# A change to a kernel

A Trainium2 kernel in Tile for eight cores. Each change is traced through the code before it is run; then its result is given, and at the end why.

## The inputs

From the reference program:

~~~python
kernel_name = 'mk_adaln_d1_jaxref_r2_3463e7'
~~~

The reference program's inputs, by name, type and shape, before any split over the cores:

~~~text
L0_attn_x: bfloat16 [4, 2048, 512]
L0_attn_Wq: bfloat16 [512, 512]
L0_attn_bq: bfloat16 [512]
L0_attn_Wk: bfloat16 [512, 512]
L0_attn_bk: bfloat16 [512]
L0_attn_Wv: bfloat16 [512, 512]
L0_attn_bv: bfloat16 [512]
L0_attn_Wo: bfloat16 [512, 512]
L0_attn_bo: bfloat16 [512]
L0_ffn_Wg: bfloat16 [512, 16]
L0_ffn_bg: bfloat16 [16]
L0_ffn_W1: bfloat16 [16, 512, 2048]
L0_ffn_b1: bfloat16 [16, 2048]
L0_ffn_W2: bfloat16 [16, 2048, 512]
L0_ffn_b2: bfloat16 [16, 512]
L0_c: bfloat16 [4, 512]
L0_wmod: bfloat16 [512, 3072]
~~~

## The kernel

This version passes the check below.

~~~python
import concourse.bass as bass
from concourse import mybir
from concourse.bass import IndirectOffsetOnAxis
BF = mybir.dt.bfloat16
F32 = mybir.dt.float32
I32 = mybir.dt.int32
U32 = mybir.dt.uint32
ALU = mybir.AluOpType
ACTF = mybir.ActivationFunctionType
AX = mybir.AxisListType
GROUPS = [list(range(8))]
ROW = 259
SCALE = 1.0 / 32 ** 0.5
EPS = 1e-5
ALL = ("core_a", "core_b", "hbm")
def input_shard_spec():
    return {
        "L0_wmod": (None, ALL),
        "L0_attn_Wk": (None, ALL),
        "L0_attn_Wo": (ALL, None),
        "L0_ffn_W1": (ALL, None, None),
        "L0_ffn_b1": (ALL, None),
        "L0_ffn_W2": (ALL, None, None),
        "L0_ffn_b2": (ALL, None),
    }
def kernel(tc, ins, outs):
    nc = tc.nc
    V, S, G, T, SY = nc.vector, nc.scalar, nc.gpsimd, nc.tensor, nc.sync
    x4 = ins["L0_attn_x"]
    xflat = x4.rearrange("b l d -> (b l) d")
    out = outs[0].rearrange("b l d -> (b l) d")
    pid = nc.partition_id()
    xg = nc.dram_tensor("xg", [8192, ROW], I32)
    def after(later, earlier, why):
        tc.add_manual_dep(
            later.ins, earlier.ins.name,
            mybir.DependencyInfo(mybir.DependencyClass.Sync, mybir.DependencyReason.DATA), reason=why)
    with (
        tc.sbuf_pool(name="const", bufs=1) as cp,
        tc.sbuf_pool(name="wts", bufs=1) as wp,
        tc.psum_pool(name="ps", bufs=1) as ps,
    ):
        att = tc.sbuf_pool(name="att", bufs=2)
        kp = att.__enter__()
        S.preload_act_table_set("natural_log_exp_and_others")
        def early(shape, dt, name):
            return kp.tile(shape, dt, name=name, bufs=1)
        def tp_ps(shape, dt=BF):
            return ps.tile(shape, dt, name="tp", tag="tp", bufs=2)
        def mm_ps(shape, dt=F32):
            return ps.tile(shape, dt, name="mm", tag="mm", bufs=3)
        def sm_ps(shape, dt=F32):
            return ps.tile(shape, dt, name="sm", tag="sm", bufs=2)
        def load(eng, shape, name, src, dt=BF, pool=None):
            t = early(shape, dt, name) if pool is None else pool.tile(shape, dt, name=name)
            eng.dma_start(out=t[:], in_=src)
            return t
        c_sb = load(SY, [4, 512], "c_sb", ins["L0_c"][:, :])
        wm = load(S, [128, 4, 384], "wm", ins["L0_wmod"].rearrange("(t p) f -> p t f", p=128))
        vr = early([40, 128], BF, "vr")
        SY.dma_start(out=vr[32:36, :], in_=ins["L0_attn_bq"].rearrange("(t p) -> t p", p=128))
        SY.dma_start(out=vr[36:40, :], in_=ins["L0_attn_bv"].rearrange("(t p) -> t p", p=128))
        SY.dma_start(out=vr[0:32, :], in_=ins["L0_ffn_b1"].rearrange("e (t p) -> (e t) p", p=128))
        Wko = load(S, [128, 4, 64], "Wko", ins["L0_attn_Wk"].rearrange("(t p) d -> p t d", p=128))
        Wq = load(S, [128, 4, 512], "Wq", ins["L0_attn_Wq"].rearrange("(t p) d -> p t d", p=128))
        Woo = load(SY, [64, 512], "Woo", ins["L0_attn_Wo"][:, :])
        xt = early([128, 8, 512], BF, "xt")
        xv = xflat.rearrange("(j k p) d -> p j k d", k=8, p=128)
        def load_x(lo, hi, dep=None):
            d = SY.dma_start(out=xt[:, lo:hi, :], in_=xv[:, lo:hi, bass.ds(pid, 1), :])
            if dep is not None:
                after(d, dep, "the second half comes behind the modulation")
        load_x(0, 2)
        S_sb = load(SY, [64, 512], "S_sb", x4.rearrange("b (n s) d -> (b n) s d", s=128)[:, 0, :])
        Wv = load(SY, [128, 4, 512], "Wv", ins["L0_attn_Wv"].rearrange("(t p) d -> p t d", p=128))
        load_x(2, 4)
        bo4 = early([4, 512], BF, "bo4")
        Wg = cp.tile([128, 4, 16], BF, name="Wg")
        bg4 = early([4, 16], BF, "bg4")
        b2r = cp.tile([1, 2, 512], BF, name="b2r")
        def late_loads(dep):
            load_x(4, 8, dep)
            SY.dma_start(out=bo4[:], in_=ins["L0_attn_bo"].rearrange("(o d) -> o d", o=1).to_broadcast([4, 512]))
            SY.dma_start(out=Wg[:], in_=ins["L0_ffn_Wg"].rearrange("(t p) e -> p t e", p=128))
            SY.dma_start(out=bg4[:], in_=ins["L0_ffn_bg"].rearrange("(o d) -> o d", o=1).to_broadcast([4, 16]))
            SY.dma_start(out=b2r[:], in_=ins["L0_ffn_b2"].rearrange("(o e) d -> o e d", o=1))
        W1s = [wp.tile([128, 4, 2048], BF, name="W1_%d" % e, bufs=1) for e in range(2)]
        W2s = [wp.tile([128, 16, 512], BF, name="W2_%d" % e, bufs=1) for e in range(2)]
        def load_w1(e, dep):
            for t in range(4):
                d = SY.dma_start(out=W1s[e][:, t, :], in_=ins["L0_ffn_W1"][e, t * 128:(t + 1) * 128, :])
                after(d, dep, "weights come behind the attention's loads")
        def load_w2(e, dep):
            for t in range(4):
                d = SY.dma_start(
                    out=W2s[e][:, t * 4:(t + 1) * 4, :],
                    in_=ins["L0_ffn_W2"][e, t * 512:(t + 1) * 512, :].rearrange("(t p) d -> p t d", p=128))
                after(d, dep, "weights come behind the attention's loads")
        def band(t, pat, lo, width, cm):
            G.affine_select(out=t, in_=t, pattern=pat, compare_op=ALU.is_ge, fill=0.0, base=lo, channel_multiplier=cm)
            G.affine_select(out=t, in_=t, pattern=[[-st, n] for st, n in pat], compare_op=ALU.is_ge, fill=0.0,
                            base=width - 1 - lo, channel_multiplier=-cm)
        ident = cp.tile([128, 128], BF, name="ident")
        identf = cp.tile([128, 128], F32, name="identf")
        with tc.high_priority():
            for one in (ident, identf):
                G.memset(one[:], 1.0)
                G.affine_select(out=one[:], in_=one[:], pattern=[[-1, 128]], compare_op=ALU.is_equal,
                                fill=0.0, base=0, channel_multiplier=1)
        warm = early([128, 512], BF, "warm")
        V.memset(warm[:], 0.0)
        wps = ps.tile([128, 512], F32, name="warmps", tag="ix", bufs=1)
        for i in range(6):
            T.matmul(wps[:], lhsT=warm[:, 0:128], rhs=warm[:], start=True, stop=True)
        triu = cp.tile([128, 128], BF, name="triu")
        G.memset(triu[:], 1.0)
        G.affine_select(out=triu[:], in_=triu[:], pattern=[[1, 128]], compare_op=ALU.is_gt,
                        fill=0.0, base=0, channel_multiplier=-1)
        ones = cp.tile([128, 128], BF, name="ones")
        G.memset(ones[:], 1.0)
        epsb = cp.tile([128, 1], F32, name="epsb")
        G.memset(epsb[:], EPS)
        zer = cp.tile([128, 64], F32, name="zer")
        G.memset(zer[:], 0.0)
        iota_i = cp.tile([128, 128], I32, name="iota_i")
        G.iota(iota_i[:], pattern=[[1, 128]], base=0, channel_multiplier=0)
        selT = cp.tile([4, 4, 128], BF, name="selT")
        G.tensor_copy(selT[:], ident[0:4, 0:4].unsqueeze(2).to_broadcast([4, 4, 128]))
        bsel = cp.tile([4, 64], BF, name="bsel")
        G.memset(bsel[:], 1.0)
        band(bsel[:], [[1, 64]], 0, 16, -16)
        moff = cp.tile([4, 64], BF, name="moff")
        G.tensor_scalar(moff[:], bsel[:], -1.0, 1e30, op0=ALU.add, op1=ALU.mult)
        pid2 = cp.tile([128, 2], I32, name="pid2")
        V.tensor_copy(pid2[:], iota_i[:, bass.ds(pid * 2, 2)])
        own = cp.tile([64, 8, 1], BF, name="own")
        V.tensor_copy(own[:], ident[0:64, 0:64].rearrange("p (j k) -> p j k", k=8)[:, :, bass.ds(pid, 1)])
        selh = cp.tile([64, 8, 128], BF, name="selh")
        prow_i = cp.tile([128, 1], I32, name="prow_i")
        G.iota(prow_i[:], pattern=[[0, 1]], base=1, channel_multiplier=1)
        prow = cp.tile([128, 1], F32, name="prow")
        G.tensor_copy(prow[:], prow_i[:])
        blkf = cp.tile([128, 64], BF, name="blkf")
        G.tensor_copy(blkf[:], iota_i[:, 0:64])
        shift = cp.tile([32, 4, 128], BF, name="shift")
        G.memset(shift[:], 1.0)
        G.affine_select(out=shift[:], in_=shift[:], pattern=[[-32, 4], [1, 128]], compare_op=ALU.is_equal,
                        fill=0.0, base=0, channel_multiplier=-1)
        ET = mybir.EngineType
        order = tc.manual_schedule(engines={ET.PE, ET.DVE, ET.Activation, ET.Pool})
        order.__enter__()
        def rstd_of(dst, var, n, P=128):
            lnv = kp.tile([P, n], F32, name="lnv%d" % n, bufs=4)
            S.activation(lnv[:], var, ACTF.Ln, bias=epsb[0:P, :])
            S.activation(dst, lnv[:], ACTF.Exp, scale=-0.5)
        Mb = early([128, 8, 5, 64], BF, "Mb")
        Nb = early([128, 8, 5, 64], BF, "Nb")
        Mloc = early([128, 5, 64], BF, "Mloc")
        Nloc = early([128, 5, 64], BF, "Nloc")
        G.memset(Mloc[:, 4, :], 0.0)
        G.memset(Nloc[:, 4, :], 0.0)
        mod = early([4, 8, 384], F32, "mod")
        mymod = early([4, 384], F32, "mymod")
        cc0 = tc.collective(replica_groups=GROUPS, shared_outs=[mod[:], Mb[:], Nb[:]], sems=3)
        cc = cc0.__enter__()
        modf = mod[:].rearrange("p a b -> p (a b)")
        def mrow(i):
            return modf[:, i * 512:(i + 1) * 512]
        cps0 = sm_ps([128, 4, 4], BF)
        for t in range(4):
            T.transpose(cps0[:, t, :], c_sb[:, t * 128:(t + 1) * 128], ident[0:4, 0:4])
        es = early([128, 4, 4], F32, "es")
        S.activation(es[:], cps0[:], ACTF.Exp, scale=-1.0)
        V.tensor_scalar(es[:], es[:], 1.0, None, op0=ALU.add)
        V.reciprocal(es[:], es[:])
        sT = early([128, 4, 4], F32, "sT")
        V.tensor_tensor(sT[:], es[:], cps0[:], op=ALU.mult)
        shi = early([128, 4, 4], BF, "shi")
        V.tensor_copy(shi[:], sT[:])
        slo = early([128, 4, 4], BF, "slo")
        V.tensor_tensor(slo[:], sT[:], shi[:], op=ALU.subtract)
        vps = tp_ps([128, 40])
        T.transpose(vps[:], vr[:], ident[0:40, 0:40])
        vcol = cp.tile([128, 40], F32, name="vcol")
        S.copy(vcol[:], vps[:])
        b4 = cp.tile([128, 8, 4], BF, name="b4")
        V.tensor_copy(b4[:], vcol[:, 32:40].unsqueeze(2).to_broadcast([128, 8, 4]))
        mps = mm_ps([4, 384])
        for i, st in enumerate((shi, slo)):
            for t in range(4):
                T.matmul(mps[:], lhsT=st[:, t, :], rhs=wm[:, t, :], start=(i == 0 and t == 0), stop=(i == 1 and t == 3))
        S.copy(mymod[:], mps[:])
        inc_mod = cc.remote_dma_broadcast_einops(mod[:], mymod[:], remote_sem=cc.sems[0], repeat="R p f -> S p R f")
        def product(dst, full, own, bias, loc, sem):
            p = mm_ps([128, 5, 64])
            for it in range(4):
                for et in range(4):
                    T.matmul(p[:, it, :], lhsT=full[:, et, it * 128:(it + 1) * 128], rhs=own[:, et, :], start=et == 0, stop=et == 3)
            for et in range(4):
                T.matmul(p[0:4, 4, :], lhsT=b4[:, bias + et, :], rhs=own[:, et, :], start=et == 0, stop=et == 3)
            S.copy(loc[:, 0:4, :], p[:, 0:4, :])
            last = S.copy(loc[0:4, 4, :], p[0:4, 4, :])
            return cc.remote_dma_broadcast_einops(
                dst[:].rearrange("p r a b -> p r (a b)"), loc[:].rearrange("p a b -> p (a b)"),
                remote_sem=sem, repeat="R p f -> S p R f"), last
        inc_m, _ = product(Mb, Wq, Wko, 0, Mloc, cc.sems[1])
        wop = tp_ps([128, 4, 64])
        for et in range(4):
            T.transpose(wop[:, et, :], Woo[:, et * 128:(et + 1) * 128], ident[0:64, 0:64])
        WoTo = early([128, 4, 64], BF, "WoTo")
        mvs = early([128, 8, 2], F32, "mvs")
        rs1 = early([128, 8], F32, "rs1")
        xhs = {}
        hT = early([128, 4, 8, 128], BF, "hT")
        def ln1_stats(j):
            st = kp.tile([128, 6], F32, name="st", bufs=4)
            V.bn_stats(st[:], xt[:, j, :])
            V.bn_aggr(mvs[:, j, :], st[:])
        def ln1_xh(j, eng):
            xhs[j] = kp.tile([128, 512], BF, name="xh", bufs=6)
            eng.tensor_scalar(xhs[j][:], xt[:, j, :], mvs[:, j, 0:1], rs1[:, j:j + 1], op0=ALU.subtract, op1=ALU.mult)
        def ln1_t(j):
            p = tp_ps([128, 4, 128])
            for t in range(4):
                T.transpose(p[:, t, :], xhs[j][:, t * 128:(t + 1) * 128], ident[:])
            return p
        def ln1_h(j, eng, p=None):
            b = j // 2
            p = ln1_t(j) if p is None else p
            for t in range(4):
                sc, bi = ca1[:, t, b:b + 1], cols[:, 0, t, b:b + 1]
                if eng is S or (eng is None and t < 2):
                    S.activation(hT[:, t, j, :], p[:, t, :], ACTF.Identity, bias=bi, scale=sc)
                else:
                    V.tensor_scalar(hT[:, t, j, :], p[:, t, :], sc, bi, op0=ALU.mult, op1=ALU.add)
        cols = cp.tile([128, 4, 4, 4], F32, name="cols")
        ca1 = cp.tile([128, 4, 4], F32, name="ca1")
        cb1 = cp.tile([128, 4, 4], F32, name="cb1")
        sbT = cp.tile([128, 4, 4], BF, name="sbT")
        gab = early([4, 512], BF, "gab")
        def mod_cols():
            ps_ = sm_ps([128, 4, 4, 4])
            for k, i in enumerate((0, 1, 3, 4)):
                for t in range(4):
                    T.transpose(ps_[:, k, t, :], modf[:, i * 512 + t * 128:i * 512 + (t + 1) * 128], identf[0:4, 0:4])
            V.tensor_copy(cols[:], ps_[:])
        def pair_rstd(j):
            rstd_of(rs1[:, j:j + 2], mvs[:, j:j + 2, 1], 2)
        ln1_stats(0)
        ln1_stats(1)
        V.tensor_copy(WoTo[:], wop[:])
        stS = kp.tile([64, 6], F32, name="stS")
        V.bn_stats(stS[:], S_sb[:])
        mvS = kp.tile([64, 2], F32, name="mvS")
        V.bn_aggr(mvS[:], stS[:])
        pair_rstd(0)
        rsS = kp.tile([64, 1], F32, name="rsS")
        rstd_of(rsS[:], mvS[:, 1:2], 1, 64)
        ln1_xh(0, V)
        ln1_xh(1, V)
        V.tensor_scalar(S_sb[:], S_sb[:], mvS[:, 0:1], rsS[:], op0=ALU.subtract, op1=ALU.mult)
        inc_n, _ = product(Nb, Wv, WoTo, 4, Nloc, cc.sems[2])
        t0, t1 = ln1_t(0), ln1_t(1)
        ln1_stats(2)
        G.tensor_copy(selh[:], own[:].to_broadcast([64, 8, 128]))
        cc.wait_inc(cc.sems[0], inc_mod, acquire=[mod[:]])
        mod_cols()
        V.tensor_scalar(ca1[:], cols[:, 1, :, :], 1.0, None, op0=ALU.add)
        pS = sm_ps([128, 4, 64], BF)
        for t in range(4):
            T.transpose(pS[:, t, :], S_sb[:, t * 128:(t + 1) * 128], ident[0:64, 0:64])
        ln1_h(0, V, t0)
        ln1_h(1, S, t1)
        hST = early([128, 4, 64], BF, "hST")
        hSf = early([128, 4, 4, 16], F32, "hSf")
        V.tensor_tensor(hSf[:], pS[:].rearrange("p t (b n) -> p t b n", b=4),
                        ca1[:].unsqueeze(3).to_broadcast([128, 4, 4, 16]), op=ALU.mult)
        V.tensor_tensor(hST[:].rearrange("p t (b n) -> p t b n", b=4), hSf[:],
                        cols[:, 0, :, :].unsqueeze(3).to_broadcast([128, 4, 4, 16]), op=ALU.add)
        tab = cp.tile([4, 3, 512], BF, name="tab")
        G.tensor_scalar(tab[:, 0, :], mrow(4), 1.0, None, op0=ALU.add)
        G.tensor_copy(tab[:, 1, :], mrow(3))
        up, dn, ge = (kp.tile([4, 512], F32, name=n, bufs=1) for n in ("gup", "gdn", "gge"))
        G.tensor_scalar(up[:], mrow(5), 0.25, None, op0=ALU.max)
        G.tensor_scalar(dn[:], mrow(5), -0.25, None, op0=ALU.min)
        G.tensor_scalar(ge[:], mrow(5), 0.0, None, op0=ALU.is_ge)
        G.tensor_tensor(up[:], up[:], dn[:], op=ALU.subtract)
        G.tensor_tensor(up[:], up[:], ge[:], op=ALU.mult)
        G.tensor_tensor(tab[:, 2, :], up[:], dn[:], op=ALU.add)
        for i in range(7):
            T.matmul(wps[:], lhsT=warm[:, 0:128], rhs=warm[:], start=True, stop=True)
        cc.wait_inc(cc.sems[1], inc_m, acquire=[Mb[:]])
        M = early([128, 4, 512], BF, "M")
        M4 = M[:].rearrange("p a (r b) -> p a r b", r=8)
        Mv = Mb[:].rearrange("p r a b -> p a r b")
        kbr = early([1, 512], BF, "kbr")
        V.tensor_copy(kbr[:].rearrange("p (r b) -> p r b", r=8), Mb[0:1, :, 4, :])
        S.copy(M4[:, :, 6:8, :], Mv[:, 0:4, 6:8, :])
        got_m = V.tensor_copy(M4[:, :, 0:6, :], Mv[:, 0:4, 0:6, :])
        late_loads(got_m)
        load_w1(0, got_m)
        sg = kp.tile([4, 512], F32, name="sg", bufs=1)
        mg = kp.tile([4, 512], F32, name="mg", bufs=1)
        S.activation(mg[:], mrow(2), ACTF.Abs, scale=2.0)
        kps = sm_ps([128, 4, 2], BF)
        for jt in range(4):
            T.transpose(kps[:, jt, 0:1], kbr[:, jt * 128:(jt + 1) * 128], ident[0:1, 0:1])
        kb = cp.tile([128, 4], F32, name="kb")
        V.tensor_scalar(kb[:], kps[:, :, 0], SCALE, None, op0=ALU.mult)
        qTs = {}
        def q_half(p, b, half, k):
            if half == 0 and k == 0:
                qTs[b] = kp.tile([128, 4, 256], BF, name="qT", bufs=3)
            jt = 2 * half + k
            for it in range(4):
                T.matmul(p[:, k, :], lhsT=M[:, it, jt * 128:(jt + 1) * 128],
                         rhs=hT[:, it, 2 * b:2 * b + 2, :].rearrange("p a s -> p (a s)"), start=it == 0, stop=it == 3)
        def q_out(p, b, half):
            for k in range(2):
                jt = 2 * half + k
                S.activation(qTs[b][:, jt, :], p[:, k, :], ACTF.Identity, bias=kb[:, jt:jt + 1], scale=SCALE)
        def make_q(b, half):
            p = mm_ps([128, 2, 256])
            q_half(p, b, half, 0)
            q_half(p, b, half, 1)
            q_out(p, b, half)
        def softmax_a(sc, P, n, tag):
            nb = kp.tile([P, 1], F32, name="nb" + tag)
            V.tensor_reduce(nb[:], sc, axis=AX.X, op=ALU.max, negate=True)
            sm = kp.tile([P, 1], F32, name="smm" + tag)
            ex = kp.tile([P, n], F32, name="ex" + tag)
            S.activation(ex[:], sc, ACTF.Exp, bias=nb[:], accum_out=sm[:])
            return ex, sm
        def softmax_b(dst, ex, sm):
            V.reciprocal(sm[:], sm[:])
            V.tensor_scalar(dst, ex[:], sm[:], None, op0=ALU.mult)
        qsp = sm_ps([128, 4, 64])
        for jt in range(4):
            for it in range(4):
                T.matmul(qsp[:, jt, :], lhsT=M[:, it, jt * 128:(jt + 1) * 128], rhs=hST[:, it, :], start=it == 0, stop=it == 3)
        ln1_stats(3)
        pair_rstd(2)
        qS = early([128, 4, 64], BF, "qS")
        V.scalar_tensor_tensor(qS[:], qsp[:], SCALE, kb[:].unsqueeze(2).to_broadcast([128, 4, 64]), op0=ALU.mult, op1=ALU.add)
        make_q(0, 0)
        gps = sm_ps([64, 64])
        for it in range(4):
            T.matmul(gps[:], lhsT=qS[:, it, :], rhs=hST[:, it, :], start=it == 0, stop=False)
        T.matmul(gps[:], lhsT=bsel[:], rhs=moff[:], start=False, stop=True)
        ln1_xh(2, V)
        ln1_xh(3, V)
        V.tensor_scalar(sg[:], mrow(2), 0.0, -0.5, op0=ALU.is_ge, op1=ALU.add)
        V.scalar_tensor_tensor(gab[:], mg[:], 0.5, sg[:], op0=ALU.max, op1=ALU.mult)
        ag = early([64, 64], BF, "ag")
        exg, smg = softmax_a(gps[:], 64, 64, "g")
        make_q(0, 1)
        softmax_b(ag[:], exg, smg)
        t2 = ln1_t(2)
        gbcs = []
        def gate_rows(b):
            p = mm_ps([128, 512])
            T.matmul(p[:], lhsT=selT[:, b, :], rhs=gab[:], start=True, stop=True)
            gbc = early([128, 512], BF, "gbc%d" % b)
            if b == 0:
                V.tensor_copy(gbc[:], p[:])
            else:
                S.copy(gbc[:], p[:])
            gbcs.append(gbc)
        t3 = ln1_t(3)
        g8 = mm_ps([64, 512])
        T.matmul(g8[:], lhsT=bsel[:], rhs=gab[:], start=True, stop=True)
        ga8 = early([64, 512], BF, "ga8")
        cc.wait_inc(cc.sems[2], inc_n, acquire=[Nb[:]])
        cc0.__exit__(None, None, None)
        live = [dict() for _ in range(8)]
        def scores(a):
            d = live[a]
            ba, s = divmod(a, 2)
            sc = sm_ps([128, 128])
            for it in range(4):
                T.matmul(sc[:], lhsT=qTs[ba][:, it, s * 128:(s + 1) * 128], rhs=hT[:, it, a, :], start=it == 0, stop=it == 3)
            d["ex"], d["sm"] = softmax_a(sc[:], 128, 128, "a")
        gate_rows(0)
        scores(0)
        rrow = early([4, 512], BF, "rrow")
        V.scalar_tensor_tensor(rrow[:].rearrange("p (r a) -> p r a", r=8), Nb[0:4, :, 4, :], 2.0,
                               bo4[:].rearrange("p (r a) -> p r a", r=8), op0=ALU.mult, op1=ALU.add)
        vsp = mm_ps([64, 512])
        for it in range(4):
            T.matmul(vsp[:], lhsT=hST[:, it, :], rhs=Nb[:, :, it, :], start=it == 0, stop=it == 3)
        S.copy(ga8[:], g8[:])
        agp = sm_ps([64, 64], BF)
        T.transpose(agp[:], ag[:], ident[0:64, 0:64])
        agT = early([64, 64], BF, "agT")
        V.tensor_copy(agT[:], agp[:])
        vS = early([64, 512], BF, "vS")
        S.copy(vS[:], vsp[:])
        ln1_h(2, V, t2)
        ln1_h(3, S, t3)
        R = early([64, 512], BF, "R")
        def head_rows():
            rp8 = mm_ps([64, 512])
            T.matmul(rp8[:], lhsT=bsel[:], rhs=rrow[:], start=True, stop=False)
            T.matmul(rp8[:], lhsT=agT[:], rhs=vS[:], start=False, stop=True)
            V.tensor_tensor(R[:], rp8[:], ga8[:], op=ALU.mult)
        lhi = cp.tile([4, 16], BF, name="lhi")
        llo = cp.tile([4, 16], BF, name="llo")
        WgB = cp.tile([128, 4, 4, 16], BF, name="WgB")
        def second_rows():
            V.tensor_scalar(cb1[:], cols[:, 3, :, :], 1.0, None, op0=ALU.add)
            V.tensor_copy(sbT[:], cols[:, 2, :, :])
            lps = sm_ps([4, 16])
            for it in range(4):
                T.matmul(lps[:], lhsT=sbT[:, it, :], rhs=Wg[:, it, :], start=it == 0, stop=it == 3)
            for b in range(4):
                V.tensor_tensor(WgB[:, b, :, :], Wg[:], cb1[:, :, b:b + 1].to_broadcast([128, 4, 16]), op=ALU.mult)
            lrow = cp.tile([4, 16], F32, name="lrow")
            V.tensor_tensor(lrow[:], lps[:], bg4[:], op=ALU.add)
            V.tensor_copy(lhi[:], lrow[:])
            V.tensor_tensor(llo[:], lrow[:], lhi[:], op=ALU.subtract)
        xr = cp.tile([128, 8, ROW], I32, name="xr")
        Ejs = [cp.tile([128, 8], U32, name="E%d" % j) for j in range(8)]
        mk = cp.tile([128, 2, 64], BF, name="mk")
        cum = cp.tile([128, 2, 65], BF, name="cum")
        G.memset(cum[:], 0.0)
        slots = cp.tile([32, 64], F32, name="slots")
        G.memset(slots[:], 0.0)
        metas = [xr[:, j, 256:259].bitcast(F32) for j in range(8)]
        x1s = [xr[:, j, 0:256].bitcast(BF) for j in range(8)]
        def tick(t):
            a = t if t < 8 else None
            b = t - 1 if 0 <= t - 1 < 8 else None
            c = t - 2 if 0 <= t - 2 < 8 else None
            e = t + 4 if t < 4 else None
            if a is not None:
                d = live[a]
                ba = a // 2
                if a > 0:
                    scores(a)
            if c is not None:
                xh2T = kp.tile([128, 4, 128], BF, name="xh2T")
                p = tp_ps([128, 4, 128])
                for q in range(4):
                    T.transpose(p[:, q, :], live[c]["xh2"][:, q * 128:(q + 1) * 128], ident[:])
                S.copy(xh2T[:], p[:])
            if t in ROUTES:
                route_mask(*ROUTES[t])
            if b is not None:
                st = kp.tile([128, 6], F32, name="st", bufs=4)
                V.bn_stats(st[:], x1s[b])
                V.bn_aggr(metas[b][:, 0:2], st[:])
            if a is not None:
                vp = mm_ps([128, 512])
                for it in range(4):
                    T.matmul(vp[:], lhsT=hT[:, it, a, :], rhs=Nb[:, :, it, :], start=it == 0, stop=it == 3)
                at = kp.tile([128, 128], BF, name="at")
                softmax_b(at[:], d["ex"], d["sm"])
            if b is not None:
                rstd_of(metas[b][:, 1:2], metas[b][:, 1:2], 1)
            if t == 0:
                head_rows()
            if a is not None:
                v = kp.tile([128, 512], BF, name="v")
                V.tensor_tensor(v[:], vp[:], gbcs[ba][:], op=ALU.mult)
            if e is not None:
                ln1_stats(e)
                rstd_of(rs1[:, e:e + 1], mvs[:, e, 1:2], 1)
            if t < 6:
                qp = mm_ps([128, 2, 256])
                q_half(qp, t // 2 + 1, t % 2, 0)
            if c is not None:
                lp = sm_ps([128, 16])
                for q in range(4):
                    T.matmul(lp[:], lhsT=xh2T[:, q, :], rhs=WgB[:, c // 2, q, :], start=q == 0, stop=False)
                T.matmul(lp[:], lhsT=selT[:, c // 2, :], rhs=lhi[:], start=False, stop=False)
                T.matmul(lp[:], lhsT=selT[:, c // 2, :], rhs=llo[:], start=False, stop=True)
            if a is not None:
                p = tp_ps([128, 128])
                T.transpose(p[:], at[:], ident[:])
                atT = kp.tile([128, 128], BF, name="atT")
                S.copy(atT[:], p[:])
            if b is not None:
                live[b]["xh2"] = kp.tile([128, 512], BF, name="xh2", bufs=3)
                V.tensor_scalar(live[b]["xh2"][:], x1s[b], metas[b][:, 0:1], metas[b][:, 1:2], op0=ALU.subtract, op1=ALU.mult)
            if e is not None:
                ln1_xh(e, V)
            if c is not None:
                m8 = kp.tile([128, 8], F32, name="m8")
                i8 = kp.tile([128, 8], U32, name="i8", bufs=3)
                V.max_with_indices(m8[:], i8[:], lp[:])
                nm = kp.tile([128, 1], F32, name="nm")
                V.tensor_scalar(nm[:], m8[:, 0:1], -1.0, None, op0=ALU.mult)
                ex2 = kp.tile([128, 16], F32, name="ex2")
                sm2 = kp.tile([128, 1], F32, name="sm2")
                S.activation(ex2[:], lp[:], ACTF.Exp, bias=nm[:], accum_out=sm2[:])
                live[c]["inc"] = cc.remote_dma_broadcast_einops(
                    Ejs[c][:], i8[:, 0:1], remote_sem=cc.sems[c], repeat="R p f -> S p (R f)")
            if t < 6:
                q_half(qp, t // 2 + 1, t % 2, 1)
                q_out(qp, t // 2 + 1, t % 2)
            if c is not None:
                V.reciprocal(metas[c][:, 2:3], sm2[:])
                live[c]["incx"] = cc.remote_dma_broadcast_einops(
                    xg[c * 1024:(c + 1) * 1024, :], xr[:, c, :], remote_sem=cc.sems[8 + c], repeat="R p f -> S (R p) f")
            if t in ROUTES:
                route_keys(*ROUTES[t])
            if a is not None:
                op = mm_ps([128, 512])
                T.matmul(op[:], lhsT=ident[:], rhs=xt[:, a, :], start=True, stop=False)
                T.matmul(op[:], lhsT=selh[:, a, :], rhs=R[:], start=False, stop=False)
                T.matmul(op[:], lhsT=atT[:], rhs=v[:], start=False, stop=True)
            if e is not None:
                te = ln1_t(e)
            if a is not None:
                S.copy(x1s[a], op[:])
            if e is not None:
                ln1_h(e, None, te)
            if t == 0:
                second_rows()
            if t in (1, 3, 5):
                gate_rows((t + 1) // 2)
            if t - 1 in ROUTES:
                route_slots(*ROUTES[t - 1])
            if t >= 5:
                arrive(t - 5)
        ROUTES = {5: (0, 2), 7: (2, 2), 9: (4, 2), 10: (6, 1), 11: (7, 1)}
        def route_mask(j, n):
            w, bl = 8 * n, slice(8 * j, 8 * (j + n))
            for k in range(n):
                cc.wait_inc(cc.sems[j + k], live[j + k]["inc"], acquire=[Ejs[j + k][:]])
                live[j]["seen"] = V.tensor_tensor(
                    mk[:, :, 8 * (j + k):8 * (j + k + 1)], Ejs[j + k][:].unsqueeze(1).to_broadcast([128, 2, 8]),
                    pid2[:].unsqueeze(2).to_broadcast([128, 2, 8]), op=ALU.is_equal)
            for e in range(2):
                V.tensor_tensor_scan(cum[:, e, 8 * j + 1:8 * j + w + 1], mk[:, e, bl], zer[:, 0:w],
                                     cum[:, e, 8 * j:8 * j + 1], op0=ALU.add, op1=ALU.add)
            rp = ps.tile([128, 2, w], F32, name="rp%d" % n, tag="ix", bufs=1)
            T.matmul(rp[:], lhsT=triu[:], rhs=mk[:, :, bl], start=True, stop=False)
            T.matmul(rp[:], lhsT=ones[:], rhs=cum[:, :, bl], start=False, stop=True)
            live[j]["pos"] = rp
        def route_keys(j, n):
            w, bl = 8 * n, slice(8 * j, 8 * (j + n))
            pos = live[j]["pos"]
            def rt(shape, dt, name):
                return kp.tile(shape, dt, name="%s%d" % (name, n), bufs=1 if n == 2 else 2)
            ok = rt([128, 2, w], F32, "ok")
            V.scalar_tensor_tensor(ok[:], pos[:], 512.0, mk[:, :, bl], op0=ALU.is_lt, op1=ALU.mult)
            k0 = rt([128, w], F32, "k0")
            V.scalar_tensor_tensor(k0[:], pos[:, 0, :], 1.0, ok[:, 0, :], op0=ALU.add, op1=ALU.mult)
            k1 = rt([128, w], F32, "k1")
            V.scalar_tensor_tensor(k1[:], pos[:, 1, :], 513.0, ok[:, 1, :], op0=ALU.add, op1=ALU.mult)
            ki = rt([128, w], I32, "ki")
            V.scalar_tensor_tensor(ki[:], k0[:], -1.0, k1[:], op0=ALU.add, op1=ALU.add)
            hi = rt([128, w], I32, "hi")
            V.tensor_scalar(hi[:], ki[:], 5, None, op0=ALU.arith_shift_right)
            lo = rt([128, w], I32, "lo")
            V.tensor_scalar(lo[:], ki[:], 31, None, op0=ALU.bitwise_and)
            iob = iota_i[:, 0:32].unsqueeze(1).to_broadcast([128, w, 32])
            oh = rt([128, w, 32], BF, "oh")
            V.tensor_tensor(oh[:], hi[:].unsqueeze(2).to_broadcast([128, w, 32]), iob, op=ALU.is_equal)
            Bm = rt([128, w, 2, 32], BF, "Bm")
            S.activation(Bm[:, :, 0, :], oh[:], ACTF.Copy, scale=prow[:])
            A = rt([128, w, 32], BF, "A")
            V.tensor_tensor(A[:], lo[:].unsqueeze(2).to_broadcast([128, w, 32]), iob, op=ALU.is_equal)
            eng = V if n == 1 else G
            eng.tensor_tensor(Bm[:, :, 1, :], oh[:], blkf[:, bl].unsqueeze(2).to_broadcast([128, w, 32]), op=ALU.mult)
            live[j]["A"], live[j]["B"] = A, Bm
        def route_slots(j, n):
            A, Bm = live[j]["A"], live[j]["B"]
            ips = ps.tile([32, 64], F32, name="ips", tag="ix", bufs=1)
            for i in range(8 * n):
                T.matmul(ips[:], lhsT=A[:, i, :], rhs=Bm[:, i, :, :].rearrange("p a h -> p (a h)"), start=i == 0, stop=i == 8 * n - 1)
            V.tensor_tensor(slots[:], slots[:], ips[:], op=ALU.add)
        def arrive(j):
            xgj = xg[j * 1024:(j + 1) * 1024, :]
            cc.wait_inc(cc.sems[8 + j], live[j]["incx"], acquire=[xgj])
        def base(c, behind):
            rows = slice(c * 256, (c + 1) * 256)
            d = SY.dma_start(out=out[rows, :], in_=xg[rows, 0:256].bitcast(BF), cond=(pid == 0))
            if behind is not None:
                after(d, behind, "base rows come behind the exchange")
        with tc.collective(replica_groups=GROUPS, shared_outs=[xg[:, :]] + [e[:] for e in Ejs], sems=16) as cc:
            for t in range(13):
                tick(t)
            load_w2(0, live[7]["seen"])
            order.__exit__(None, None, None)
        slb = cp.tile([32, 2, 8, 4], BF, name="slb")
        V.tensor_copy(slb[:], slots[:].rearrange("p (v q h) -> p v q h", v=2, h=4))
        ip2 = sm_ps([128, 2, 8])
        for h in range(4):
            T.matmul(ip2[:], lhsT=shift[:, h, :], rhs=slb[:, :, :, h], start=h == 0, stop=h == 3)
        ipv = cp.tile([128, 2, 8], F32, name="ipv")
        V.tensor_copy(ipv[:], ip2[:])
        idp = cp.tile([128, 8], F32, name="idp")
        V.scalar_tensor_tensor(idp[:], ipv[:, 1, :], 128.0, ipv[:, 0, :], op0=ALU.mult, op1=ALU.add)
        bad = cp.tile([128, 8], F32, name="bad")
        V.tensor_scalar(bad[:], idp[:], 0.5, 16384.0, op0=ALU.is_lt, op1=ALU.mult)
        idx = cp.tile([128, 8], I32, name="idx")
        V.scalar_tensor_tensor(idx[:], idp[:], -1.0, bad[:], op0=ALU.add, op1=ALU.add)
        att.__exit__(None, None, None)
        late = tc.sbuf_pool(name="late", bufs=2, reuse_waits="tile")
        kp = late.__enter__()
        gts = []
        for q in range(8):
            gt = kp.tile([128, ROW], I32, name="gt%d" % q, bufs=1)
            G.memset(gt[:], 0)
            gts.append(gt)
        for q in range(8):
            gath = G.indirect_dma_start(out=gts[q][:], out_offset=None, in_=xg[:, :],
                                        in_offset=IndirectOffsetOnAxis(ap=idx[:, q:q + 1], axis=0),
                                        bounds_check=8191, oob_is_err=False)
        for c in range(32):
            base(c, gath)
        load_w1(1, gath)
        load_w2(1, gath)
        bti = cp.tile([128, 8], I32, name="bti")
        V.tensor_scalar(bti[:], idx[:], 11, None, op0=ALU.arith_shift_right)
        ohb = cp.tile([128, 8, 4], BF, name="ohb")
        V.tensor_tensor(ohb[:], bti[:].unsqueeze(2).to_broadcast([128, 8, 4]),
                        iota_i[:, 0:4].unsqueeze(1).to_broadcast([128, 8, 4]), op=ALU.is_equal)
        obp = tp_ps([4, 8, 128])
        for q in range(8):
            T.transpose(obp[:, q, :], ohb[:, q, :], ident[:])
        obT = cp.tile([4, 8, 128], BF, name="obT")
        V.tensor_copy(obT[:], obp[:])
        idall = kp.tile([128, 8, 8], I32, name="idall", bufs=1)
        yas = [kp.tile([128, 8, 512], BF, name="ya%d" % q, bufs=1) for q in range(8)]
        def prep(q):
            meta = gts[q][:, 256:259].bitcast(F32)
            xq = kp.tile([128, 512], BF, name="xq")
            V.tensor_scalar(xq[:], gts[q][:, 0:256].bitcast(BF), meta[:, 0:1], meta[:, 1:2], op0=ALU.subtract, op1=ALU.mult)
            pc = sm_ps([128, 512])
            T.matmul(pc[:], lhsT=obT[:, q, :], rhs=tab[:, 0, :], start=True, stop=True)
            h1 = kp.tile([128, 512], F32, name="h1")
            V.tensor_tensor(h1[:], xq[:], pc[:], op=ALU.mult)
            pb = sm_ps([128, 512])
            T.matmul(pb[:], lhsT=obT[:, q, :], rhs=tab[:, 1, :], start=True, stop=True)
            h2 = kp.tile([128, 512], BF, name="h2")
            V.tensor_tensor(h2[:], h1[:], pb[:], op=ALU.add)
            p = tp_ps([128, 4, 128])
            for t in range(4):
                T.transpose(p[:, t, :], h2[:, t * 128:(t + 1) * 128], ident[:])
            hT = kp.tile([128, 4, 128], BF, name="hT", bufs=3)
            S.copy(hT[:], p[:])
            pg = sm_ps([128, 512])
            T.matmul(pg[:], lhsT=obT[:, q, :], rhs=tab[:, 2, :], start=True, stop=True)
            gbt = kp.tile([128, 512], BF, name="gbt", bufs=3)
            S.copy(gbt[:], pg[:])
            return hT, gbt
        with tc.collective(replica_groups=GROUPS, shared_outs=[idall[:]] + [y[:] for y in yas], sems=8) as cc:
            nxt = prep(0)
            for q in range(8):
                e, i = divmod(q, 4)
                hT, gbt = nxt
                if q < 7:
                    nxt = prep(q + 1)
                aT = kp.tile([128, 16, 128], BF, name="aT")
                for hg in range(4):
                    p = mm_ps([128, 4, 128])
                    for h in range(4):
                        ht = hg * 4 + h
                        for t in range(4):
                            T.matmul(p[:, h, :], lhsT=W1s[e][:, t, ht * 128:(ht + 1) * 128], rhs=hT[:, t, :], start=t == 0, stop=t == 3)
                    for h in range(4):
                        ht = hg * 4 + h
                        bcol = vcol[:, e * 16 + ht:e * 16 + ht + 1]
                        if h % 2:
                            S.activation(aT[:, ht, :], p[:, h, :], ACTF.Relu, bias=bcol)
                        else:
                            V.tensor_scalar(aT[:, ht, :], p[:, h, :], bcol, 0.0, op0=ALU.add, op1=ALU.max)
                p = mm_ps([128, 512])
                for ht in range(16):
                    T.matmul(p[:], lhsT=aT[:, ht, :], rhs=W2s[e][:, ht, :], start=ht == 0, stop=False)
                T.matmul(p[:], lhsT=ones[0:1, :], rhs=b2r[:, e, :], start=False, stop=True)
                meta = gts[q][:, 256:259].bitcast(F32)
                y1 = kp.tile([128, 512], F32, name="y1")
                V.scalar_tensor_tensor(y1[:], p[:], meta[:, 2:3], gbt[:], op0=ALU.mult, op1=ALU.mult)
                y2 = kp.tile([128, 512], BF, name="y2")
                V.tensor_tensor(y2[:], y1[:], gts[q][:, 0:256].bitcast(BF), op=ALU.add)
                inc = 0
                if q == 0:
                    inc += cc.remote_dma_broadcast_einops(idall[:], idx[:], remote_sem=cc.sems[0], repeat="R p f -> S p R f")
                inc += cc.remote_dma_broadcast_einops(yas[q][:], y2[:], remote_sem=cc.sems[q], repeat="R p f -> S p R f")
                cc.wait_inc(cc.sems[q], inc, acquire=[yas[q][:]] + ([idall[:]] if q == 0 else []))
                for r in range(8):
                    sc_i = G.indirect_dma_start(out=out[:, :], out_offset=IndirectOffsetOnAxis(ap=idall[:, r, q:q + 1], axis=0),
                                                in_=yas[q][:, r, :], in_offset=None, bounds_check=8191, oob_is_err=False)
                    tc.declare_no_dep(sc_i.ins, group="sc", reason="rows of distinct tokens")
                    tc.add_to_no_dep_group("sc", sc_i.ins)
        late.__exit__(None, None, None)
~~~

## The check

Each version is built for the chip and then run in the instruction-level simulator with its race detector on. The run must end, and the outputs must be finite and agree with the reference within bounds. A version can fail by a data race, a semaphore race, a deadlock, NaN or inf, wrong values, a read of memory that it has not written, or a refusal by the build. The simulator fills memory that was never written with NaN and refuses most reads of bytes that still belong to an earlier tile. Tile gives a tile its slot at its first write; tiles of one tag take their slots in the order in which the code first writes them, while other ready work may be reordered; a deadlock over slots is found when the kernel is built.

## Change 1, to the kernel above

~~~diff
--- before.py
+++ after.py
@@ -224,15 +224,16 @@
             for t in range(4):
                 T.transpose(p[:, t, :], xhs[j][:, t * 128:(t + 1) * 128], ident[:])
             return p
-        def ln1_h(j, eng, p=None):
+        def ln1_part(j, eng, p, ts):
             b = j // 2
-            p = ln1_t(j) if p is None else p
-            for t in range(4):
+            for t in ts:
                 sc, bi = ca1[:, t, b:b + 1], cols[:, 0, t, b:b + 1]
-                if eng is S or (eng is None and t < 2):
+                if eng is S:
                     S.activation(hT[:, t, j, :], p[:, t, :], ACTF.Identity, bias=bi, scale=sc)
                 else:
                     V.tensor_scalar(hT[:, t, j, :], p[:, t, :], sc, bi, op0=ALU.mult, op1=ALU.add)
+        def ln1_h(j, eng, p=None):
+            ln1_part(j, eng, p, range(4))
         cols = cp.tile([128, 4, 4, 4], F32, name="cols")
         ca1 = cp.tile([128, 4, 4], F32, name="ca1")
         cb1 = cp.tile([128, 4, 4], F32, name="cb1")
@@ -287,6 +288,11 @@
         G.tensor_tensor(up[:], up[:], dn[:], op=ALU.subtract)
         G.tensor_tensor(up[:], up[:], ge[:], op=ALU.mult)
         G.tensor_tensor(tab[:, 2, :], up[:], dn[:], op=ALU.add)
+        WgB = cp.tile([128, 4, 4, 16], BF, name="WgB")
+        G.tensor_scalar(cb1[:], cols[:, 3, :, :], 1.0, None, op0=ALU.add)
+        G.tensor_copy(sbT[:], cols[:, 2, :, :])
+        for b in range(4):
+            G.tensor_tensor(WgB[:, b, :, :], Wg[:], cb1[:, :, b:b + 1].to_broadcast([128, 4, 16]), op=ALU.mult)
         for i in range(7):
             T.matmul(wps[:], lhsT=warm[:, 0:128], rhs=warm[:], start=True, stop=True)
         cc.wait_inc(cc.sems[1], inc_m, acquire=[Mb[:]])
@@ -299,6 +305,8 @@
         got_m = V.tensor_copy(M4[:, :, 0:6, :], Mv[:, 0:4, 0:6, :])
         late_loads(got_m)
         load_w1(0, got_m)
+        load_w2(0, got_m)
+        load_w1(1, got_m)
         sg = kp.tile([4, 512], F32, name="sg", bufs=1)
         mg = kp.tile([4, 512], F32, name="mg", bufs=1)
         S.activation(mg[:], mrow(2), ACTF.Abs, scale=2.0)
@@ -373,6 +381,9 @@
         cc.wait_inc(cc.sems[2], inc_n, acquire=[Nb[:]])
         cc0.__exit__(None, None, None)
         live = [dict() for _ in range(8)]
+        def late_stats(e):
+            ln1_stats(e)
+            rstd_of(rs1[:, e:e + 1], mvs[:, e, 1:2], 1)
         def scores(a):
             d = live[a]
             ba, s = divmod(a, 2)
@@ -397,6 +408,7 @@
         S.copy(vS[:], vsp[:])
         ln1_h(2, V, t2)
         ln1_h(3, S, t3)
+        late_stats(4)
         R = early([64, 512], BF, "R")
         def head_rows():
             rp8 = mm_ps([64, 512])
@@ -405,15 +417,10 @@
             V.tensor_tensor(R[:], rp8[:], ga8[:], op=ALU.mult)
         lhi = cp.tile([4, 16], BF, name="lhi")
         llo = cp.tile([4, 16], BF, name="llo")
-        WgB = cp.tile([128, 4, 4, 16], BF, name="WgB")
-        def second_rows():
-            V.tensor_scalar(cb1[:], cols[:, 3, :, :], 1.0, None, op0=ALU.add)
-            V.tensor_copy(sbT[:], cols[:, 2, :, :])
+        def gate_bias():
             lps = sm_ps([4, 16])
             for it in range(4):
                 T.matmul(lps[:], lhsT=sbT[:, it, :], rhs=Wg[:, it, :], start=it == 0, stop=it == 3)
-            for b in range(4):
-                V.tensor_tensor(WgB[:, b, :, :], Wg[:], cb1[:, :, b:b + 1].to_broadcast([128, 4, 16]), op=ALU.mult)
             lrow = cp.tile([4, 16], F32, name="lrow")
             V.tensor_tensor(lrow[:], lps[:], bg4[:], op=ALU.add)
             V.tensor_copy(lhi[:], lrow[:])
@@ -437,34 +444,35 @@
                 ba = a // 2
                 if a > 0:
                     scores(a)
+            if t == 1:
+                gate_bias()
+            if t in ROUTES:
+                route_mask(*ROUTES[t])
             if c is not None:
                 xh2T = kp.tile([128, 4, 128], BF, name="xh2T")
                 p = tp_ps([128, 4, 128])
                 for q in range(4):
                     T.transpose(p[:, q, :], live[c]["xh2"][:, q * 128:(q + 1) * 128], ident[:])
                 S.copy(xh2T[:], p[:])
-            if t in ROUTES:
-                route_mask(*ROUTES[t])
             if b is not None:
                 st = kp.tile([128, 6], F32, name="st", bufs=4)
                 V.bn_stats(st[:], x1s[b])
                 V.bn_aggr(metas[b][:, 0:2], st[:])
+                rstd_of(metas[b][:, 1:2], metas[b][:, 1:2], 1)
             if a is not None:
+                at = kp.tile([128, 128], BF, name="at")
+                softmax_b(at[:], d["ex"], d["sm"])
                 vp = mm_ps([128, 512])
                 for it in range(4):
                     T.matmul(vp[:], lhsT=hT[:, it, a, :], rhs=Nb[:, :, it, :], start=it == 0, stop=it == 3)
-                at = kp.tile([128, 128], BF, name="at")
-                softmax_b(at[:], d["ex"], d["sm"])
-            if b is not None:
-                rstd_of(metas[b][:, 1:2], metas[b][:, 1:2], 1)
             if t == 0:
                 head_rows()
-            if a is not None:
-                v = kp.tile([128, 512], BF, name="v")
-                V.tensor_tensor(v[:], vp[:], gbcs[ba][:], op=ALU.mult)
             if e is not None:
-                ln1_stats(e)
-                rstd_of(rs1[:, e:e + 1], mvs[:, e, 1:2], 1)
+                ln1_xh(e, V)
+                te = ln1_t(e)
+                ln1_part(e, S, te, (0, 1))
+            if t - 1 in ROUTES:
+                route_hots(*ROUTES[t - 1])
             if t < 6:
                 qp = mm_ps([128, 2, 256])
                 q_half(qp, t // 2 + 1, t % 2, 0)
@@ -479,11 +487,10 @@
                 T.transpose(p[:], at[:], ident[:])
                 atT = kp.tile([128, 128], BF, name="atT")
                 S.copy(atT[:], p[:])
-            if b is not None:
-                live[b]["xh2"] = kp.tile([128, 512], BF, name="xh2", bufs=3)
-                V.tensor_scalar(live[b]["xh2"][:], x1s[b], metas[b][:, 0:1], metas[b][:, 1:2], op0=ALU.subtract, op1=ALU.mult)
+                v = kp.tile([128, 512], BF, name="v")
+                V.tensor_tensor(v[:], vp[:], gbcs[ba][:], op=ALU.mult)
             if e is not None:
-                ln1_xh(e, V)
+                ln1_part(e, V, te, (2, 3))
             if c is not None:
                 m8 = kp.tile([128, 8], F32, name="m8")
                 i8 = kp.tile([128, 8], U32, name="i8", bufs=3)
@@ -495,13 +502,18 @@
                 S.activation(ex2[:], lp[:], ACTF.Exp, bias=nm[:], accum_out=sm2[:])
                 live[c]["inc"] = cc.remote_dma_broadcast_einops(
                     Ejs[c][:], i8[:, 0:1], remote_sem=cc.sems[c], repeat="R p f -> S p (R f)")
+            if c == 7:
+                send_rows(6)
+            if b is not None:
+                live[b]["xh2"] = kp.tile([128, 512], BF, name="xh2", bufs=3)
+                V.tensor_scalar(live[b]["xh2"][:], x1s[b], metas[b][:, 0:1], metas[b][:, 1:2], op0=ALU.subtract, op1=ALU.mult)
             if t < 6:
                 q_half(qp, t // 2 + 1, t % 2, 1)
                 q_out(qp, t // 2 + 1, t % 2)
             if c is not None:
                 V.reciprocal(metas[c][:, 2:3], sm2[:])
-                live[c]["incx"] = cc.remote_dma_broadcast_einops(
-                    xg[c * 1024:(c + 1) * 1024, :], xr[:, c, :], remote_sem=cc.sems[8 + c], repeat="R p f -> S (R p) f")
+                if c != 6:
+                    send_rows(c)
             if t in ROUTES:
                 route_keys(*ROUTES[t])
             if a is not None:
@@ -509,21 +521,24 @@
                 T.matmul(op[:], lhsT=ident[:], rhs=xt[:, a, :], start=True, stop=False)
                 T.matmul(op[:], lhsT=selh[:, a, :], rhs=R[:], start=False, stop=False)
                 T.matmul(op[:], lhsT=atT[:], rhs=v[:], start=False, stop=True)
-            if e is not None:
-                te = ln1_t(e)
-            if a is not None:
                 S.copy(x1s[a], op[:])
-            if e is not None:
-                ln1_h(e, None, te)
-            if t == 0:
-                second_rows()
+            if e is not None and e < 7:
+                late_stats(e + 1)
             if t in (1, 3, 5):
                 gate_rows((t + 1) // 2)
             if t - 1 in ROUTES:
-                route_slots(*ROUTES[t - 1])
+                route_late(*ROUTES[t - 1])
+            if t - SLOTLAG in ROUTES:
+                route_slots(*ROUTES[t - SLOTLAG])
             if t >= 5:
                 arrive(t - 5)
-        ROUTES = {5: (0, 2), 7: (2, 2), 9: (4, 2), 10: (6, 1), 11: (7, 1)}
+                if t < 10:
+                    base(4 * (t - 5), None)
+        SLOTLAG = 2
+        def send_rows(c):
+            live[c]["incx"] = cc.remote_dma_broadcast_einops(
+                xg[c * 1024:(c + 1) * 1024, :], xr[:, c, :], remote_sem=cc.sems[8 + c], repeat="R p f -> S (R p) f")
+        ROUTES = {5: (0, 2), 7: (2, 2), 8: (4, 2), 9: (6, 1), 10: (7, 1)}
         def route_mask(j, n):
             w, bl = 8 * n, slice(8 * j, 8 * (j + n))
             for k in range(n):
@@ -555,16 +570,23 @@
             V.tensor_scalar(hi[:], ki[:], 5, None, op0=ALU.arith_shift_right)
             lo = rt([128, w], I32, "lo")
             V.tensor_scalar(lo[:], ki[:], 31, None, op0=ALU.bitwise_and)
+            live[j]["hl"] = hi, lo
+        def route_hots(j, n):
+            w, bl = 8 * n, slice(8 * j, 8 * (j + n))
+            hi, lo = live[j]["hl"]
+            def rt(shape, dt, name):
+                return kp.tile(shape, dt, name="%s%d" % (name, n), bufs=1 if n == 2 else 2)
             iob = iota_i[:, 0:32].unsqueeze(1).to_broadcast([128, w, 32])
             oh = rt([128, w, 32], BF, "oh")
             V.tensor_tensor(oh[:], hi[:].unsqueeze(2).to_broadcast([128, w, 32]), iob, op=ALU.is_equal)
             Bm = rt([128, w, 2, 32], BF, "Bm")
-            S.activation(Bm[:, :, 0, :], oh[:], ACTF.Copy, scale=prow[:])
             A = rt([128, w, 32], BF, "A")
             V.tensor_tensor(A[:], lo[:].unsqueeze(2).to_broadcast([128, w, 32]), iob, op=ALU.is_equal)
             eng = V if n == 1 else G
             eng.tensor_tensor(Bm[:, :, 1, :], oh[:], blkf[:, bl].unsqueeze(2).to_broadcast([128, w, 32]), op=ALU.mult)
-            live[j]["A"], live[j]["B"] = A, Bm
+            live[j]["A"], live[j]["B"], live[j]["oh"] = A, Bm, oh
+        def route_late(j, n):
+            S.activation(live[j]["B"][:, :, 0, :], live[j]["oh"][:], ACTF.Copy, scale=prow[:])
         def route_slots(j, n):
             A, Bm = live[j]["A"], live[j]["B"]
             ips = ps.tile([32, 64], F32, name="ips", tag="ix", bufs=1)
@@ -582,7 +604,6 @@
         with tc.collective(replica_groups=GROUPS, shared_outs=[xg[:, :]] + [e[:] for e in Ejs], sems=16) as cc:
             for t in range(13):
                 tick(t)
-            load_w2(0, live[7]["seen"])
             order.__exit__(None, None, None)
         slb = cp.tile([32, 2, 8, 4], BF, name="slb")
         V.tensor_copy(slb[:], slots[:].rearrange("p (v q h) -> p v q h", v=2, h=4))
@@ -610,8 +631,8 @@
                                         in_offset=IndirectOffsetOnAxis(ap=idx[:, q:q + 1], axis=0),
                                         bounds_check=8191, oob_is_err=False)
         for c in range(32):
-            base(c, gath)
-        load_w1(1, gath)
+            if c % 4 or c > 16:
+                base(c, gath)
         load_w2(1, gath)
         bti = cp.tile([128, 8], I32, name="bti")
         V.tensor_scalar(bti[:], idx[:], 11, None, op0=ALU.arith_shift_right)
~~~

### Trace

1. Hunks in order.
- `ln1_part(j, eng, p, ts)` is split out of `ln1_h`; `ca1`, `cols`, `hT`.
- `WgB`, `cb1`, `sbT` move to Pool, in front of `cc.wait_inc(cc.sems[1], ...)`; they read `cols` and `Wg`.
- `load_w2(0, got_m)` and `load_w1(1, got_m)` move up.
- `late_stats` is added; `second_rows` shrinks to `gate_bias`, called at tick 1 (tag "sm").
- `tick` is reordered: mask before xh2T, `ln1_t(e)` early (tag "tp"), `v` later, `xh2` later, `send_rows`.
- `ROUTES` becomes `{5: (0, 2), 7: (2, 2), 8: (4, 2), 9: (6, 1), 10: (7, 1)}`. `route_keys` is split into keys, `route_hots` (tick +1) and `route_late` (+1), and `route_slots` moves to +2, with kp tags "A2", "Bm2", "oh2" and PSUM tag "ix".
- `base` is issued early for c = 0, 4, 8, 12, 16.

2. Does `ln1_h` still need `ln1_t`? The remaining calls pass `t0` to `t3`, so `p` is never None. For e = 4..7, parts (0,1) on ScalarE and (2,3) on VectorE cover all four t.

3. Pool `WgB`: are all inputs written before the read? `cols` is written by `mod_cols()`, which comes earlier. `Wg` is created by `Wg = cp.tile([128, 4, 16], BF, name="Wg")`, and its only writer is `SY.dma_start(out=Wg[:], ...)` inside `late_loads`. That function is called as `late_loads(got_m)`, after the new `G.tensor_tensor(WgB[:, b, :, :], Wg[:], ...)`. In the passing code the read stood in `second_rows`, called at tick 0, behind the load. Here the read is traced before any write of the tile, so Tile sees no RAW edge; the later DMA is only a WAR after it. This is a real fault: the bytes read are not the gate weights. What the builder does with a tile whose read precedes its first write is not shown on the page.

4. Operand legality of the move: Pool reads `cols`, `Wg`, `cb1`, all SBUF, and writes SBUF. The Trainium skill's PSUM page bars GpSimd from PSUM only, and no PSUM operand appears. `gate_bias` reads `lps` on VectorE with `bg4` from SBUF, a single PSUM input.

5. `late_stats(4)` before the ticks, then `late_stats(e + 1)` for e = 4..6 at ticks 0..2. `ln1_xh(e, V)` at tick 0 uses e = 4, whose statistics stand ready; at tick 3, e = 7 was prepared at tick 2. `xt[:, 4:8]` is loaded by `late_loads`, earlier in the code. Tile orders these.

6. PSUM tag "tp" (2 slots) at tick 2: xh2T's p is read by `S.copy(xh2T...)`; `te` takes a slot and holds it to `ln1_part(e, V, te, (2, 3))`; at's p takes the other once xh2T's p is freed. No reader of an older tile stands behind the write that needs its slot. Tag "mm" (3 slots) at tick 0: vp, rp8, qp, then op needs a slot, and the readers of vp and rp8 precede op's matmuls. This closes.

7. Early `base`: tick 5 gives c = 0, tick 9 gives c = 16; `rows` for c = 4k is the start of chunk k, after `arrive(k)` acquired it. The later loop skips exactly `c % 4 == 0 and c <= 16`, so 20, 24, 28 remain. All 32 are covered once. `send_rows(6)` at tick 9 precedes `arrive(6)` at tick 11; `metas[6][:, 2:3]` was written at tick 8.

8. Route timetable by hand (mask and keys at T, hots and late at T+1, slots at T+2):
- (0,2): 5, 6, 7.
- (2,2): 7, 8, 9.
- (4,2): 8, 9, 10.
- (6,1): 9, 10, 11.
- (7,1): 10, 11, 12.
All slots fall inside `range(13)`. Within a tick the code order is mask, hots, keys, late, slots.

9. Slots of the n = 2 tiles: `bufs=1 if n == 2 else 2`, name "A2". The tag must follow the name, since all `early` tiles come from one line and live together. So there is one "A2" slot and one "Bm2" slot. First trip: A of (0,2) is written at tick 6 and read at tick 7 by `lhsT=A[:, i, :]`; A of (2,2) is written at tick 8, after that. Fine. Next: A of (2,2) is read by `route_slots(2, 2)` at the end of tick 9, yet `route_hots(4, 2)` runs in the middle of tick 9 and writes a new A2. That write on VectorE must wait for the matmuls of `route_slots(2, 2)` on TensorE, which stand later in code.

10. Can TensorE go ahead and reach those matmuls? They write `ips`, tag "ix", `bufs=1`. In tick 9 `route_mask(6, 1)` has already put `rp` into that slot. Its readers are `ok`, `k0`, `k1` of `route_keys(6, 1)` on VectorE, placed after `route_hots(4, 2)` in the same tick. `manual_schedule` covers PE, DVE, Activation and Pool until after tick 12, so VectorE cannot bring the keys forward. The circle: A2 of (4,2) on VectorE waits for `route_slots(2, 2)`; that waits for the "ix" slot; the slot waits for `route_keys(6, 1)`; those stand behind A2 of (4,2) on VectorE. There is no way out of it.

11. Could `ips` of (2,2) take "ix" before `rp` of (6,1)? Tiles of one tag are first written in code order, and the mask precedes the slots in tick 9. That exit is shut. "Bm2" on Pool meets the same wait: its write `eng.tensor_tensor(Bm[:, :, 1, :], ...)` of (4,2) needs the release by `route_slots(2, 2)`.

12. n = 1 tiles: two slots for A1 and Bm1, and only two groups use them, so nothing waits there. `hi2`/`lo2` of (4,2) are written in keys at tick 8, after `route_hots(2, 2)` of tick 8 read the old ones. These close.

13. Weighing. Two faults are certain: the early read of `Wg`, and the slot cycle at tick 9. The cycle is found while the kernel is built, before any simulated read. The read of `Wg` could be met first only if the builder itself rejects a read that precedes the tile's first write, which no printed line shows. If the read instead has to wait for its tile's slot, the DMA that would give the slot is ordered behind the read, again a cycle. The forecast is a deadlock at the build, with the unwritten `Wg` read as the near alternative.

Verdict before the run: it deadlocks (chance of passing: 2 in 100).

### Result

The version deadlocked.

~~~text
concourse.bass_interp.DeadlockException: Deadlock detected!
Tile A2_1317 (needed by I-1318, InstTensorTensor from kernel.py::584) is waiting for a slot of tag 'A2' (without tag= or offset=, a tile's tag is its name) of pool 'att' (bufs=1); all of that tag's slots are held by A2_1262.
Tile Bm2_1316 (needed by I-1319, InstTensorTensor from kernel.py::586) is waiting for a slot of tag 'Bm2' (without tag= or offset=, a tile's tag is its name) of pool 'att' (bufs=1); all of that tag's slots are held by Bm2_1261.
Tile ips_1353 (needed by I-1354, InstMatmult from kernel.py::594) is waiting for a slot of tag 'ix' of pool 'ps' (bufs=1); all of that tag's slots are held by rp1_1304.
If the tiles on a line above must be live at the same time, raise bufs= for their tag or give some of them another tag.
Core 0, ins I-1329, InstMax from kernel.py::497 deadlocked waiting for instruction I-1318, InstTensorTensor from kernel.py::584 to start in instruction I-1329
Core 0, ins I-1330, InstMaxIndex from kernel.py::497 deadlocked waiting for instruction I-1329, InstMax from kernel.py::497 to complete in instruction I-1330
Core 0, ins I-1332, InstTensorScalarPtr from kernel.py::499 deadlocked waiting for instruction I-1329, InstMax from kernel.py::497 to complete in instruction I-1332
Core 0, ins I-1332, InstTensorScalarPtr from kernel.py::499 deadlocked waiting for instruction I-1330, InstMaxIndex from kernel.py::497 to start in instruction I-1332
Core 0, ins I-1335, InstActivation from kernel.py::502 deadlocked waiting for instruction I-1330, InstMaxIndex from kernel.py::497 to complete in instruction I-1335
Core 0, ins I-1335, InstActivation from kernel.py::502 deadlocked waiting for instruction I-1332, InstTensorScalarPtr from kernel.py::499 to complete in instruction I-1335
Core 0, ins I-1336, InstRemoteDMABroadcastHostgenTriggerAnt from kernel.py::503 deadlocked waiting for instruction I-1330, InstMaxIndex from kernel.py::497 to complete in instruction I-1336
[cut]
~~~

## Trying a fix

Steps 9 and 10 found it: `A2_1317` and `Bm2_1316` are group (4,2), held out by (2,2)'s `A2_1262` and `Bm2_1261`. `ips_1353` would free them, but `rp1_1304` holds "ix". Slots must precede the same tick's mask. Step 3's unwritten `Wg` is mended too.

~~~diff
--- before.py
+++ after.py
@@ -77,4 +77,5 @@
         bo4 = early([4, 512], BF, "bo4")
         Wg = cp.tile([128, 4, 16], BF, name="Wg")
+        SY.dma_start(out=Wg[:], in_=ins["L0_ffn_Wg"].rearrange("(t p) e -> p t e", p=128))
         bg4 = early([4, 16], BF, "bg4")
         b2r = cp.tile([1, 2, 512], BF, name="b2r")
@@ -82,5 +83,4 @@
             load_x(4, 8, dep)
             SY.dma_start(out=bo4[:], in_=ins["L0_attn_bo"].rearrange("(o d) -> o d", o=1).to_broadcast([4, 512]))
-            SY.dma_start(out=Wg[:], in_=ins["L0_ffn_Wg"].rearrange("(t p) e -> p t e", p=128))
             SY.dma_start(out=bg4[:], in_=ins["L0_ffn_bg"].rearrange("(o d) -> o d", o=1).to_broadcast([4, 16]))
             SY.dma_start(out=b2r[:], in_=ins["L0_ffn_b2"].rearrange("(o e) d -> o e d", o=1))
@@ -447,4 +447,6 @@
             if t == 1:
                 gate_bias()
+            if t - SLOTLAG in ROUTES:
+                route_slots(*ROUTES[t - SLOTLAG])
             if t in ROUTES:
                 route_mask(*ROUTES[t])
@@ -529,6 +531,4 @@
             if t - 1 in ROUTES:
                 route_late(*ROUTES[t - 1])
-            if t - SLOTLAG in ROUTES:
-                route_slots(*ROUTES[t - SLOTLAG])
             if t >= 5:
                 arrive(t - 5)
~~~

At tick 9 `ips` of (2,2) follows `rp` of (4,2), whose keys ended tick 8, and precedes `rp` of (6,1) and the new A2 and Bm2. Ticks 7, 10, 11 and 12 close likewise, with no added buffer. `Wg` is loaded before Pool reads it. The risk left is a fault hidden in the early `base` copies or in Pool's mixed-type product; it looks small. Chance of passing: 84 in 100.

The patched version passed the check.

The pass confirms that the patched version builds and computes right values in the simulator; it was not run on a chip. The patch cures the slot cycle without a further buffer or dependency. It gives up most of the gap between `route_late` and the slots' matmuls, which now stand ahead of the next tick's transposes, and `Wg`'s place behind `got_m` in the code. No run tested the `Wg` edit alone.

## Why change 1 failed

The stated rule decides it: tiles of one tag are first written in code order, so on a one-slot tag the last reader of a tile must not wait, directly or through others, for anything that can only come after the next tile's first write.

Before the change, `route_slots(2, 2)` stood at the end of tick 8 and `route_mask(4, 2)` in tick 9, so the groups of two never overlapped. At tick 10 the A and Bm of (6,1) had names of their own, and `route_keys(6, 1)` read its `rp`, which shares "ix", without waiting for `route_slots(4, 2)` behind it.

For `Wg` the rule is that a read is ordered only behind writes that precede it in the code; the old `second_rows` stood behind the load.

On a chip. The build stops while the instructions are being ordered, so no program exists and nothing reaches a chip.

On a chip. The build stops while the instructions are being ordered, so no program exists and nothing reaches a chip.

The trace in hindsight. The forecast was right. Steps 9 to 11 decided it, and the message names the same holders.

Step 13's remark that the early `Wg` read might itself become a cycle was a guess about the builder, and the printed lines speak against it: they name no `Wg` tile, and Bm2_1261, which holds its slot, is first written on Pool, behind the `WgB` block in the order that `manual_schedule` fixes, so the builder had let that read pass.

Step 3's second fault is real in the code, and the patched version does not have it. What that fault would have done alone was not run.

To carry over. When a pipeline stage is delayed by a tick, list for each tag which tile's last reader now comes after the first write of the tile that needs its slot; with one slot that is the next tile. Then check whether that reader waits, directly or through the slot of another tag, for work that stands behind that write on the blocked engine.
